# A change to a kernel

A Trainium2 kernel in raw Bass. Each change is traced through the code before it is run; then its result is given, and at the end why.

## The inputs

From the reference program:

~~~python
kernel_name = 'mk_adaln_attn_ffn_d2_seqx_r4_b45e8d'
~~~

The reference program's inputs, by name, type and shape:

~~~text
x: float32 [4, 512, 256]
cond_64: float32 [4, 64]
fside_16xSxS_0: float32 [16, 512, 512]
mask_BxS_bf1: bool [4, 512]
mask_BxS_bk0: bool [4, 512]
L0_cond_g_norm: float32 [256]
L0_cond_Wq: float32 [256, 1024]
L0_cond_Wkv: float32 [256, 128]
L0_cond_q_scale: float32 [64]
L0_cond_k_scale: float32 [64]
L0_cond_null_attn_bias: float32 [16]
L0_cond_w0: float32 [1, 256]
L0_cond_b0: float32 [256]
L0_cond_g0: float32 [256]
L0_cond_w1: float32 [256, 256]
L0_cond_b1: float32 [256]
L0_cond_g1: float32 [256]
L0_cond_w2: float32 [256, 16]
L0_cond_b2: float32 [16]
L0_cond_Wout: float32 [1024, 256]
L0_cond_g_out: float32 [256]
L0_attn_wq: float32 [256, 256]
L0_attn_wk: float32 [256, 256]
L0_attn_wv: float32 [256, 256]
L0_attn_wo: float32 [256, 256]
L0_cond2_wt: float32 [8, 256]
L0_cond2_wg: float32 [8, 64]
L0_cond2_w_gate: float32 [8, 256, 128]
L0_cond2_w_up: float32 [8, 256, 128]
L0_cond2_w_down: float32 [8, 128, 256]
L0_cond2_sw_gate: float32 [256, 256]
L0_cond2_sw_up: float32 [256, 256]
L0_cond2_sw_down: float32 [256, 256]
L0_ffn_w1_w: float32 [1024, 256]
L0_ffn_w1_s: float32 [1024]
L0_ffn_w2_w: float32 [1024, 256]
L0_ffn_w2_s: float32 [1024]
L0_ffn_h1_w: float32 [1024, 1024]
L0_ffn_h1_s: float32 [1024]
L0_ffn_h2_w: float32 [1024, 1024]
L0_ffn_h2_s: float32 [1024]
L0_ffn_w3_w: float32 [256, 1024]
L0_ffn_w3_s: float32 [256]
L1_cond_g_in: float32 [256]
L1_cond_null_attn_bias: float32 [16]
L1_cond_Wq: float32 [256, 1024]
L1_cond_Wkv: float32 [256, 128]
L1_cond_Wo: float32 [1024, 256]
L1_cond_g_out: float32 [256]
L1_attn_wq: float32 [256, 256]
L1_attn_bq: float32 [256]
L1_attn_wk: float32 [256, 256]
L1_attn_bk: float32 [256]
L1_attn_wv: float32 [256, 256]
L1_attn_bv: float32 [256]
L1_attn_wo: float32 [256, 256]
L1_attn_bo: float32 [256]
L1_cond2_wt: float32 [8, 256]
L1_cond2_wg: float32 [8, 64]
L1_cond2_w_gate: float32 [8, 256, 128]
L1_cond2_w_up: float32 [8, 256, 128]
L1_cond2_w_down: float32 [8, 128, 256]
L1_cond2_sw_gate: float32 [256, 256]
L1_cond2_sw_up: float32 [256, 256]
L1_cond2_sw_down: float32 [256, 256]
L1_ffn_attention_mask: float32 [4, 1, 1024, 1024]
L1_ffn_position_ids: int32 [4, 1024]
L1_ffn_router_w: float32 [256, 1]
L1_ffn_router_b: float32 [1]
L1_ffn_wq: float32 [256, 256]
L1_ffn_wk: float32 [256, 256]
L1_ffn_wv: float32 [256, 256]
L1_ffn_wo: float32 [256, 256]
L1_ffn_w1: float32 [256, 1024]
L1_ffn_w2: float32 [1024, 256]
L1_ffn_ln1: float32 [256]
L1_ffn_ln2: float32 [256]
~~~

## The kernel

This version passes the check below. Parts that the changes do not touch are left out, as marked.

~~~python
from contextlib import ExitStack
import numpy as np
import concourse.bass as bass
from concourse import mybir
ALU = mybir.AluOpType
ACT = mybir.ActivationFunctionType
AX = mybir.AxisListType
F32 = mybir.dt.float32
BF16 = mybir.dt.bfloat16
U8 = mybir.dt.uint8
F32R = mybir.dt.float32r
I32 = mybir.dt.int32
U32 = mybir.dt.uint32
P = 128
B = 4
S = 512
NT = S // P
D = 256
DC = D // P
# ... lines 20 to 22 left out
MC = INNER // P
# ... lines 24 to 57 left out
    def emptied(self, item):
        return self.free[self.at[item][0]]
    def take(self, engine, item):
        k, turn = self.at[item]
        engine.wait_ge(self.full[k], turn + 1)
        return self.banks[k]
# ... lines 64 to 71 left out
        ins = dve.bn_stats(st[:, t, :], src(t))
    link(ins)
    for t in range(tiles):
        ins = dve.bn_aggr(mv[:, t, :], st[:, t, :])
# ... lines 76 to 80 left out
SET = MC // SETS
def quarters(x):
    return x.rearrange("p t (j c) -> p t j c", j=4)
def cond_tiles(nc, ctx, layer):
    sb = lambda n, s, d=F32: ctx.enter_context(nc.sbuf_tensor(f"ca{layer}_" + n, s, d))
    if layer == 0:
        w = {"wq": sb("wq", [P, DC, INNER]), "wkv": sb("wkv", [P, DC, 2 * DH]), "wo": sb("wo", [P, MC, D])}
    else:
        room = sb("room", [P, 3 * NX * D])
        gate, up, down = (room[:, n * NX * D:(n + 1) * NX * D] for n in range(3))
        cut = lambda x, lo, n, rows: x[:, lo:lo + n].rearrange("p (r k) -> p r k", r=rows)
# ... lines 92 to 145 left out
        ins = dve.tensor_reduce(w["wn"][:, c, :].rearrange("p (j c) -> p j c", j=4)[:, :, 2 * s:2 * s + 2],
                                prod[:, 512 * s:512 * s + 512].rearrange("p (j e d) -> p j e d", j=4, d=DH), AX.X, ALU.add)
# ... lines 148 to 152 left out
    def take(which, *shape):
        n, o = int(np.prod(shape)), used[which]
        used[which] += n
        x = spare[which][:, o:o + n]
        return x if len(shape) == 1 else x.rearrange("p (a b) -> p a b", b=shape[1])
    r = {"h": take(0, NP, D), "hT": take(0, DC, NPOS), "pos": take(0, NP)}
    r.update({n: take(0, D) for n in ("w0", "b0", "g0", "b1", "g1")})
    r.update(w1=take(1, DC, D), w2=take(1, DC, H), tab=take(1, NPOS)[0:H], b2=take(1, 1)[0:H])
# ... lines 161 to 171 left out
def cond_attention(nc, env, w, layer, later=None, gated=None):
    L0 = layer == 0
    X, PS, ident, a, hTs = env["X"], env["PS"], env["ident"], env["dram"], env["hTs"]
    U = MC * NT
    N = B * U
    with ExitStack() as ctx:
        sb = lambda n, s, d=F32: ctx.enter_context(nc.sbuf_tensor(f"cb{layer}_" + n, s, d))
# ... lines 179 to 186 left out
        QT = (gated["room"] if L0 else sb("QT0", [P, MC, S]), sb("QT1", [P, MC, S]))
# ... lines 188 to 193 left out
        if L0:
            sc = sb("sc", [P, 3, 2, S])
            toep, sq, nr = sb("toep", [P, H, S]), sb("sq", [P, SET, S]), sb("nr", [P, S])
# ... lines 197 to 213 left out
        def first(v):
# ... lines 215 to 492 left out
        def vector_program(dve):
# ... lines 494 to 575 left out
            def biased(v):
# ... lines 577 to 580 left out
                for e in range(2):
                    k = place(2 * m + e)
                    dve.tensor_tensor_reduce(out=biases(v, e), in0=PS[:, 2 * (v % 2) + e, 0:n], in1=biases(v, e),
                                             scale=-1.0, scalar=sneg[:, b % 2, t, k:k + 1], op0=ALU.add, op1=ALU.min,
# ... lines 585 to 880 left out
        def scalar_program(act):
            def queries(b, m):
# ... lines 883 to 887 left out
                act.activation(sq[:, m % SET, :], PS[:, bank, :], ACT.Square).then_inc(sm["ca_sq"], 1)
                act.activation(QT[b % 2][:, m, :], PS[:, bank, :], ACT.Copy).then_inc(ring.emptied(("q", b, m)), 1)
            def key_root(b):
                act.wait_ge(sm["ca_ks"], b + 1)
                act.activation(ks[:, :], ks[:, :], ACT.Sqrt).then_inc(sm["ca_krt"], 1)
# ... lines 893 to 918 left out
            def null_exponential(b):
                act.wait_ge(sm["ca_pd"], b + 1)
                act.activation(pn[:, :, :], pn[:, :, :], ACT.Exp).then_inc(sm["ca_pn"], 1)
# ... lines 922 to 929 left out
            def out_root(b):
                act.wait_ge(sm["ca_ovar"], b + 1)
                act.activation(ove[:, :], ove[:, :], ACT.Sqrt).then_inc(sm["ca_ostd"], 1)
            def turn_x(b, c):
                bank = ring.take(act, ("x", b, c))
                act.activation(xnT(b, c), PS[:, bank, :], ACT.Copy,
                               scale=w["g_in"][:, c:c + 1]).then_inc(ring.emptied(("x", b, c)), 1)
            if not L0:
                turn_x(0, 1)
                act.wait_ge(sm["ca_var"], 1)
                act.activation(ve[:, (B - 1) * NT:], ve[:, (B - 1) * NT:], ACT.Sqrt).then_inc(sm["ca_std"], 1)
            def hidden_root(layer):
                act.wait_ge(sm["rp_var"], layer + 1)
                act.activation(r["ve"], r["ve"], ACT.Sqrt).then_inc(sm["rp_std"], 1)
            def hidden_units(layer):
                for t in range(NP):
                    act.wait_ge(sm["rp_norm"], layer * NP + t + 1)
                    act.activation(r["h"][:, t, :], r["h"][:, t, :], ACT.Silu,
                                   scale=r["rstd"][:, t:t + 1]).then_inc(sm["rp_silu"], 1)
# ... lines 949 to 952 left out
            if L0:
# ... lines 954 to 956 left out
                act.activation(r["xve"][:, 0:NT], r["xve"][:, 0:NT], ACT.Sqrt).then_inc(sm["xs_std"], 1)
                move_hidden(0)
                act.wait_ge(sm["cw_sum"], 1)
                act.activation(w["sc"][:, 2:3], w["sc"][:, 1:2], ACT.Sqrt).then_inc(sm["cw_root"], 1)
# ... lines 961 to 970 left out
                for m in range(SET, MC):
                    queries(0, m)
                    if m == MC - 2:
                        act.wait_ge(sm["xs_var"], 2)
                        act.activation(r["xve"][:, NT:2 * NT], r["xve"][:, NT:2 * NT], ACT.Sqrt).then_inc(sm["xs_std"], 1)
                act.wait_ge(sm["xs_var"], 3)
                act.activation(r["xve"][:, 2 * NT:], r["xve"][:, 2 * NT:], ACT.Sqrt).then_inc(sm["xs_std"], 1)
# ... lines 978 to 1017 left out
            for t in range(NT):
                project_out(B - 1, t)
                act.wait_ge(sm["ca_ovar"], B + t)
                act.activation(ove[:, t:t + 1], ove[:, t:t + 1], ACT.Sqrt).then_inc(sm["ca_ostd"], 1)
            bank = ring.take(act, ("h", B - 1, 1))
            act.activation(hTs[:, (B - 1) * DC + 1, :], PS[:, bank, :], ACT.Copy,
                           scale=w["g_out"][:, 1:2]).then_inc(ring.emptied(("h", B - 1, 1)), 1)
# ... lines 1025 to 1091 left out
HC = 4
# ... lines 1093 to 1095 left out
def gated_tiles(nc, ctx):
    sb = lambda n, s, d=F32: ctx.enter_context(nc.sbuf_tensor("ga_" + n, s, d))
    room = sb("room", [P, MC, S])
# ... lines 1099 to 1133 left out
def gated_attention(nc, env, w):
    X, PS, ident, hTs = env["X"], env["PS"], env["ident"], env["hTs"]
    UNITS = 2 * NT
    LAST = UNITS * GROUPS
    with ExitStack() as ctx:
        sb = lambda n, s, d=F32: ctx.enter_context(nc.sbuf_tensor("gb_" + n, s, d))
# ... lines 1140 to 1164 left out
        def tensor_program(pe):
# ... lines 1166 to 1320 left out
            def turn_factors(c):
# ... lines 1322 to 1325 left out
                ins.then_inc(ring.filled(("R", c)), 1)
# ... lines 1327 to 1390 left out
        def vector_program(dve):
# ... lines 1392 to 1488 left out
            def outputs(c):
                dve.wait_ge(sm["gt_O"], c + 1)
                ring.wait_emptied(dve, ("R", c))
# ... lines 1492 to 1534 left out
        def scalar_program(act):
# ... lines 1536 to 1568 left out
            def shifted(n):
                act.wait_ge(sm["gt_a"], n + 1)
                act.activation(aa[:, n % 3], aa[:, n % 3], ACT.Exp).then_inc(sm["gt_ae"], 1)
            def probabilities(n, i):
# ... lines 1573 to 1577 left out
                for e in range(2):
                    act.wait_ge(sm["gt_T"], 2 * (UNITS * n + i) + e + 1)
                    act.activation(pt[:, n % 2, g + e, t, :], PS[:, bank + e, :], ACT.Exp).then_inc(sm["gt_E"], 1)
# ... lines 1581 to 1585 left out
            def turn_factors(c):
# ... lines 1587 to 1589 left out
                act.activation(RS[:, :], PS[:, bank, :], ACT.Copy).then_inc(ring.emptied(("R", c)), 1)
# ... lines 1591 to 1617 left out
        def pool_program(pool):
# ... lines 1619 to 1663 left out
            def factors(n):
                c, o = n // 2, n % 2
                pool.wait_ge(sm["gt_aw"], n + 1)
                if c >= 2 and o == 0:
                    ring.wait_filled(pool, ("R", c - 2))
# ... lines 1669 to 1715 left out
NX = NE + 2
G = 64
DF = 1024
FC = DF // P
def load_small(sp, a, small, sm):
    sp.dma_start(small["cond"][:, :], a["cond_columns"]).then_inc(sm["ex_small"], 16)
    sp.dma_start(small["first"][:, :], a["c_first"]).then_inc(sm["ex_small"], 16)
    for layer in range(2):
        pre = f"L{layer}_cond2_"
        sp.dma_start(small["wt"][layer][:, :, :], a[pre + "wt"].rearrange("(c p) e -> p c e", p=P)).then_inc(sm["ex_small"], 16)
        sp.dma_start(small["wg"][layer][:, :], a[pre + "wg"]).then_inc(sm["ex_small"], 16)
def ffn_tiles(nc, ctx):
    sb = lambda n, s, d=F32: ctx.enter_context(nc.sbuf_tensor("ff_" + n, s, d))
    w = {"w1": sb("w1", [P, DC, DF]), "w2": sb("w2", [P, DC, DF]), "h1": sb("h1", [P, FC, DF]), "h2": sb("h2", [P, FC, DF]),
         "w3": sb("w3", [P, FC, D]), "s3": sb("s3", [P, D])}
# ... lines 1731 to 1733 left out
def load_ffn(sp, a, w, sm):
    for n in ("w1", "w2", "h1", "h2"):
        sp.dma_start(w[n + "_s"][:, :], a[f"L0_ffn_{n}_s"]).then_inc(sm["ff_in"], 16)
    for n, sem in (("w1", "ff_in"), ("w2", "ff_in"), ("h1", "ff_h1in"), ("h2", "ff_h2in"), ("w3", "ff_w3in")):
# ... lines 1738 to 1741 left out
KH = FC // 2
KSEL = S // 8
R = KSEL - 1
# ... lines 1745 to 1750 left out
TILES = 2 * NJ + NE - 1
PAIRS = (TILES + 1) // 2
WROW = 3 * D
# ... lines 1754 to 1767 left out
        bank = self.banks[len(self.at) % len(self.banks)]
# ... lines 1769 to 1776 left out
    def emptied(self, item):
        return self.sm[f"b_free{self.at[item][0]}"]
    def wait_filled(self, engine, item):
        bank, turn = self.at[item]
        engine.wait_ge(self.sm[f"b_full{bank}"], turn + 1)
    def wait_emptied(self, engine, item):
        bank, turn = self.at[item]
        engine.wait_ge(self.sm[f"b_free{bank}"], turn + 1)
    def take(self, engine, item):
        self.wait_filled(engine, item)
        return self.at[item][0]
# ... lines 1788 to 1803 left out
def first_experts(nc, env, later):
    X, PS, ident, a, small = env["X"], env["PS"], env["ident"], env["dram"], env["small"]
    with ExitStack() as ctx:
        sb = lambda n, s, d=F32: ctx.enter_context(nc.sbuf_tensor("eb0_" + n, s, d))
# ... lines 1808 to 1810 left out
        room = later["room"]
# ... lines 1812 to 1818 left out
        g1, g2, sa, ot = sb("g1", [P, FC, S]), sb("g2", [P, FC, S]), sb("sa", [P, 2, S]), sb("ot", [P, 2, D])
# ... lines 1820 to 1825 left out
        warm = sb("warm", [P, 2])
        column_at = sb("column_at", [P, TILES])
        cut = Cutter(flat(wf["h2"][:, :, :]))
# ... lines 1829 to 1833 left out
        cut = Cutter(const)
        tri32, iota, steps, tri8, own, column = cut(P), cut(P), cut(NJ), cut(NE, NE), cut(1), cut(2 * NJ)
        cut = Cutter(flat(sa[:, :, :]))
        slots, prod, over, before = cut(NJ, NE), cut(2, NJ, NE), cut(NE, NJ), cut(NE, NE)
# ... lines 1838 to 1840 left out
        cut = Cutter(flat(ot[:, :, :])[0:1])
# ... lines 1842 to 1845 left out
        cut = Cutter(flat(g1[:, :, :]))
# ... lines 1847 to 1867 left out
        with nc.Block() as block:
            def tensor_program(pe):
# ... lines 1870 to 1990 left out
                def hidden(b):
                    turned_y.wait_emptied(pe, (b, 0))
                    turned_y.wait_emptied(pe, (b, 1))
                    for m in range(FC):
                        for ring, name in ((gates, "w1"), (ups, "w2")):
                            bank = ring.put(pe, (name, b, m))
                            for c in range(DC):
                                ins = pe.matmul(PS[:, bank, :], wf[name][:, c, m * P:m * P + P], yT[:, c, :], start=(c == 0),
                                                stop=(c == DC - 1))
                            ins.then_inc(ring.filled((name, b, m)), 1)
# ... lines 2001 to 2035 left out
                def strassen(b, step):
                    turn = 2 * (2 * b + step - 1)
                    for x in range(2):
# ... lines 2039 to 2042 left out
                        for j in range(2):
                            if step == 1:
                                ups.wait_emptied(pe, ("w2", b, 2 * j + 1))
# ... lines 2046 to 2069 left out
                        for j in range(2):
                            if step == 1:
                                ups.wait_emptied(pe, ("w2", b, KH + 2 * j + 1))
# ... lines 2073 to 2145 left out
            def vector_program(dve):
                link, stats = Chain(dve, sm["mo_chain"]), Chain(dve, sm["cs_chain"])
                first = small["first"][:, :].unsqueeze(1).to_broadcast([P, NJ, NE])
# ... lines 2149 to 2210 left out
                def hot_tiles():
                    dve.tensor_tensor(Hq, iota[:, 0:TILES].unsqueeze(1).to_broadcast([P, 2 * NJ, TILES]),
                                      hi[:, :].unsqueeze(2).to_broadcast([P, 2 * NJ, TILES]), ALU.is_equal).then_inc(sm["mo_tile_hot"], 1)
# ... lines 2214 to 2281 left out
                def gated_half(m, half):
                    item = lambda name: (name, 0, m) if half else (name, "half", m)
                    bank = ups.take(dve, item("w2"))
                    gates.wait_emptied(dve, item("w1"))
                    dve.scalar_tensor_tensor(out=g1[:, m, half * HS:half * HS + HS], in0=PS[:, bank, 0:HS],
                                             scalar=wf["w2_s"][:, m:m + 1], in1=sa[:, m % 2, 0:HS], op0=ALU.mult,
                                             op1=ALU.mult).then_inc(ups.emptied(item("w2")), 1)
# ... lines 2289 to 2293 left out
                def gated_rows(b, m):
                    bank = ups.take(dve, ("w2", b, m))
                    gates.wait_emptied(dve, ("w1", b, m))
                    dve.scalar_tensor_tensor(out=g1[:, m, :], in0=PS[:, bank, :], scalar=wf["w2_s"][:, m:m + 1],
                                             in1=sa[:, m % 2, :], op0=ALU.mult, op1=ALU.mult).then_inc(ups.emptied(("w2", b, m)), 1)
# ... lines 2299 to 2301 left out
                def first_sums(b, step, j):
                    B_, part = halves(step, j)
                    n = group(b, 1, j)
                    if step == 1:
                        ups.wait_emptied(dve, ("w2", b, KH + 2 * j + 1))
# ... lines 2307 to 2413 left out
                dve.tensor_copy(cb, small["cond"][:, :].unsqueeze(2).to_broadcast([G, B, P])).then_inc(sm["mo_cond"], 1)
# ... lines 2415 to 2491 left out
            def scalar_program(act):
# ... lines 2493 to 2536 left out
                def silu_half(m, half):
                    item = lambda name, k: (name, 0, k) if half else (name, "half", k)
                    bank = gates.take(act, item("w1", m))
                    if m >= 2:
                        ups.wait_emptied(act, item("w2", m - 2))
                    elif half:
                        ups.wait_emptied(act, ("w2", "half", FC - 2 + m))
                    act.activation(sa[:, m % 2, 0:HS], PS[:, bank, 0:HS], ACT.Silu, scale=wf["w1_s"][:, m:m + 1])\
                       .then_inc(gates.emptied(item("w1", m)), 1)
# ... lines 2546 to 2548 left out
                def silu(b, m):
                    bank = gates.take(act, ("w1", b, m))
                    if m >= 2:
                        ups.wait_emptied(act, ("w2", b, m - 2))
                    act.activation(sa[:, m % 2, :], PS[:, bank, :], ACT.Silu, scale=wf["w1_s"][:, m:m + 1])\
                       .then_inc(gates.emptied(("w1", b, m)), 1)
                def gelus(step, x, i, half, values):
                    for m in range(2):
                        tile = KH * i + 2 * x + m
                        ins = act.activation((g2 if step == 1 else g1)[:, tile, HS * half:HS * half + HS],
                                             values[:, m * HS:m * HS + HS], ACT.Gelu,
                                             scale=wf[f"h{step}_s"][:, tile:tile + 1])
                    return ins
                def strassen(b, step):
                    for x in range(2):
                        n = group(b, step, x)
                        bank = gates.take(act, ("P1", n))
                        if step == 1:
                            ups.wait_emptied(act, ("w2", b, FC - 2 + x))
# ... lines 2568 to 2587 left out
                act.activation(lg, lg, ACT.Exp).then_inc(sm["mo_exp"], 1)
# ... lines 2589 to 2625 left out
                act.activation(done, done, ACT.Sqrt).then_inc(sm["cs_std"], 1)
# ... lines 2627 to 2719 left out
GB = B // 2
GJ = GB * NT
# ... lines 2722 to 2727 left out
def second_experts(nc, env, wr, sel, out):
    X, PS, ident, a, small, dyn = env["X"], env["PS"], env["ident"], env["dram"], env["small"], env["gathers"]
    with ExitStack() as ctx:
        sb = lambda n, s, d=F32: ctx.enter_context(nc.sbuf_tensor("eb1_" + n, s, d))
        sm = Sems(ctx, nc, SECOND_SEMS + BANK_SEMS + CHOICE_SEMS)
        x_rows, y_rows = env["x_rows"], env["y_rows"]
        room = sb("room", [P, NX * WROW])
        routed = room[:, 0:NE * WROW].rearrange("p (e c n) -> p e c n", c=3, n=D)
        shared = Cutter(room[:, NE * WROW:NX * WROW])
        sw = {"gate": shared(DC, 2, EW), "up": shared(DC, 2, EW), "down": shared(2, D)}
        xs, ms, ST, Y, rest = sel["xs"], sel["ms"], sel["ST"], sel["Y"], sel["rest"]
        xT, yT = sb("xT", [P, GB, DC, S]), sb("yT", [P, DC, S])
        xT2 = flat(sel["ST"][:, :, :]).rearrange("p (b c k) -> p b c k", b=GB, c=DC)
        x_of = lambda b: xT[:, b] if b < GB else xT2[:, b - GB]
# ... lines 2742 to 2747 left out
        lg, sc, pri, sc2 = (sb(n, [P, NJ, NE]) for n in ("lg", "sc", "pri", "sc2"))
        s12 = sb("s12", [P, 2, NJ, NE])
        mx, su, m1, m2, pm, rw = (sb(n, [P, NJ]) for n in ("mx", "su", "m1", "m2", "pm", "rw"))
# ... lines 2751 to 2757 stand in the diff
        L, Hq, Hd = cut(2 * NJ, P, dtype=BF16), cut(2 * NJ, TILES, dtype=BF16), cut(2 * NJ, 2, TILES, dtype=BF16)
        assert cut.used <= 2 * YG * D
        tri, ones = sb("tri", [P, P], BF16), sb("ones", [P, P], BF16)
        ZJ = 2 * NT
        A0, A1, A2 = (sb(n, [P, ZJ + NJ, NE], BF16) for n in ("A0", "A1", "A2"))
        passed, tile_of = sb("passed", [1, TILES, NE - 1]), sb("tile_of", [1, TILES])
        s1, s2 = s12[:, 0], s12[:, 1]
        M, pi = sb("M", [P, S]), sb("pi", [P, B, NT], I32)
        numbers, index = sb("numbers", [P, B * NT]), sb("index", [P, GB], U32)
        rrep, wb, junk = sb("rrep", [P, DC, P]), sb("wb", [P, S]), sb("junk", [P, 2, S])
        own = junk[:, 0, :].rearrange("p (t k) -> p t k", k=P)
        cut = Cutter(flat(junk[:, :, :]))
        slots, prod, over, before = cut(NJ, NE), cut(2, NJ, NE), cut(NE, NJ), cut(NE, NE)
        above, eq, rank, wc = (sb(n, [P, NT]) for n in ("above", "eq", "rank", "wc"))
        hots, A = sb("hots", [P, GB, NT, P]), sb("A", [P, NT, P])
        posf, f, n, r, rc = sb("posf", [P, B * NT]), *(sb(k, [P, B * NT, HD]) for k in ("f", "n", "r", "rc"))
        sq, hn, hnT = sb("sq", [P, D]), sb("hn", [P, 2, D]), sb("hnT", [P, 2, DC, P])
        ss, rr = sb("ss", [P, B]), sb("rr", [P, B])
        ta, tb = sb("ta", [P, 2, 2 * H, HD]), sb("tb", [P, 2, 2 * H, HD])
        qp, V = sb("qp", [P, 2 * H, 32]), sb("V", [R, GB, H, AV])
# ... lines 2778 to 2784 stand in the diff
        sT = cut(H, R)
        cut = Cutter(xq[:, :, :, :, :].rearrange("p a b c d -> p (a b c d)"))
        x1, oT, o = cut(GB, D), cut(DC, P), cut(D)
        part = lambda h: slice(KSEL * h, KSEL * h + KSEL)
        pair = lambda i: range(min(2, TILES - 2 * i))
        xg_turn = lambda k: len(range(k % XG, TILES, XG)) + k // XG + 1
# ... lines 2791 to 2794 left out
        gates, ups, back, late = (Turns(sm, uses, k) for k in ((2, 3), (4, 5), (0, 1), (0, 1, 2, 3, 4, 5, 6, 7)))
        wide = lambda v: v[:, :].unsqueeze(2).to_broadcast([P, NJ, NE])
        with nc.Block() as block:
            def tensor_program(pe):
# ... lines 2799 to 2805 left out
                def cond_logits():
                    bank = logit.put(pe, "cond")
                    pe.wait_ge(sm["mo_cond"], 1)
                    for b in range(B):
                        ins = pe.matmul(PS[:, bank, b * NE:b * NE + NE], cb[:, b, :], small["wg"][1][:, :], start=True, stop=True)
                    ins.then_inc(logit.filled("cond"), 1)
                def logits(b):
# ... lines 2813 to 2815 left out
                    for t in range(NT):
                        for c in range(DC):
                            ins = pe.matmul(PS[:, bank, t * NE:t * NE + NE], x_of(b)[:, c, t * P:t * P + P],
                                            small["wt"][1][:, c, :], start=(c == 0), stop=(c == DC - 1))
# ... lines 2820 to 2908 left out
                def chosen_rows(q):
                    bank = late.put(pe, ("xs", q))
                    pe.wait_ge(sm["rc_S"], GB * q + GB)
# ... lines 2912 to 2919 left out
                def mask_columns(q):
                    bank = late.put(pe, ("A", q))
                    pe.wait_ge(sm["rc_mask"], 16 * (q + 1))
                    for kt in range(NT):
                        ins = pe.transpose(PS[:, bank, kt * P:kt * P + P], M[:, kt * P:kt * P + P], ident)
                    ins.then_inc(late.filled(("A", q)), 1)
# ... lines 2926 to 2938 left out
                def turn_normed(q, k):
                    bank = late.put(pe, ("T", q, k))
                    pe.wait_ge(sm["rb_hn"], NORMS[q, k] + 1)
                    for c in range(DC):
                        ins = pe.transpose(PS[:, bank, c * P:c * P + P], hn[:, k, c * P:c * P + P], ident)
                    if k == 0:
                        if q == 0:
                            pe.wait_ge(wr["loaded"]["rw_in"], 16 * 15)
                        late.wait_emptied(pe, ("xs", q))
                        for h in range(GB):
                            ins = pe.matmul(PS[:, bank, D + h:D + h + 1], wr["last"][:, h, :], xs[:, q, D:D + 1], start=True,
                                            stop=True)
                    ins.then_inc(late.filled(("T", q, k)), 1)
# ... lines 2952 to 2975 left out
                def token_scores(q, pair):
                    groups = (2 * pair, 2 * pair + 1)
                    banks = [late.put(pe, ("S", q, gg)) for gg in groups]
                    if pair == 0:
                        for k in range(2):
                            late.wait_emptied(pe, ("qkT", q, k))
                    for ch in range(HC):
                        for gg, bank in zip(groups, banks):
                            rows = slice(32 * gg, 32 * gg + 32)
                            for h in range(GB):
                                ins = pe.matmul(PS[part(h), bank, ch * R:ch * R + R], qkT[rows, 0, ch, part(h)],
                                                qkT[rows, 1, ch, KSEL * h:KSEL * h + R], start=True, stop=True,
                                                tile_position=(32 * gg, KSEL * h))
                            if ch == HC - 1:
                                ins.then_inc(late.filled(("S", q, gg)), 1)
                def turn_probabilities(q):
                    for j in range(HC):
                        bank = late.put(pe, ("pT", q, j))
                        if j == 0:
                            pe.wait_ge(sm["rb_exp"], q + 1)
                        for i in range(HC):
                            ins = pe.transpose(PS[0:R, bank, i * P:i * P + P], sT[:, HC * j + i, :], ident)
                        ins.then_inc(late.filled(("pT", q, j)), 1)
                def mix_values(q):
                    bank = late.put(pe, ("av", q))
                    late.wait_emptied(pe, ("v", q))
                    if q == 0:
                        pe.wait_ge(sm["rb_zero"], 1)
                    for i in range(H):
                        if i % HC == 0:
                            late.wait_emptied(pe, ("pT", q, i // HC))
                        n = HC * (i % HC) + i // HC
                        for h in range(GB):
                            ins = pe.matmul(PS[part(h), bank, n * AV:n * AV + AV], pT[:, i, part(h)], V[:, h, n, :], start=True,
                                            stop=True, tile_position=(0, KSEL * h))
                    ins.then_inc(late.filled(("av", q)), 1)
                def turn_mixed(q):
                    bank = late.put(pe, ("oT", q))
                    late.wait_emptied(pe, ("av", q))
                    for c in range(DC):
                        ins = pe.transpose(PS[:, bank, c * P:c * P + P], o[:, c * P:c * P + P], ident)
                    ins.then_inc(late.filled(("oT", q)), 1)
                def token_out(q):
                    bank = late.put(pe, ("wo", q))
                    late.wait_emptied(pe, ("oT", q))
                    for c in range(DC):
                        ins = pe.matmul(PS[:, bank, 0:D], oT[:, c, :], wr["wo"][:, c, :], start=(c == 0), stop=(c == DC - 1))
                    ins.then_inc(late.filled(("wo", q)), 1)
                def hidden(q, k):
                    bank = late.put(pe, ("h1", q, k))
                    if k == 0:
                        late.wait_emptied(pe, ("T", q, 1))
                    for i in range(KH):
                        m = KH * k + i
                        for c in range(DC):
                            ins = pe.matmul(PS[:, bank, i * P:i * P + P], wr["w1"][:, c, m * P:m * P + P], hnT[:, 1, c, :],
                                            start=(c == 0), stop=(c == DC - 1))
                    ins.then_inc(late.filled(("h1", q, k)), 1)
                def processed(q):
                    bank = late.put(pe, ("h2", q))
# ... lines 3036 to 3042 stand in the diff
                    rows = slice(KSEL * h, KSEL * h + R)
                    for half in range(2):
                        bank = late.put(pe, ("sc", b, half))
# ... lines 3046 to 3101 left out
                turn_normed(0, 0)
# ... lines 3103 to 3107 left out
                mask_columns(0)
                chosen_mask(0)
                token_scores(0, 0)
                token_scores(0, 1)
                token_weights(3)
# ... lines 3113 to 3139 stand in the diff
                processed(1)
                back_to_rows(2)
                back_to_rows(3)
            def vector_program(dve):
                link, choose, tok = Chain(dve, sm["mo_chain"]), Chain(dve, sm["rc_chain"]), Chain(dve, sm["rb_chain"])
                first = small["first"][:, :].unsqueeze(1).to_broadcast([P, NJ, NE])
# ... lines 3146 to 3164 left out
                def pick(scores, top, chosen):
                    link(dve.tensor_reduce(top[:, :], scores, AX.X, ALU.max))
                    link(dve.tensor_tensor(pri[:, :, :], scores, wide(top), ALU.is_equal))
                    link(dve.tensor_tensor(pri[:, :, :], pri[:, :, :], first, ALU.mult))
# ... lines 3169 to 3207 left out
                def hot_tiles():
                    dve.tensor_tensor(Hq, iota[:, 0:TILES].unsqueeze(1).to_broadcast([P, 2 * NJ, TILES]),
                                      hi[:, :].unsqueeze(2).to_broadcast([P, 2 * NJ, TILES]), ALU.is_equal).then_inc(sm["mo_tile_hot"], 1)
# ... lines 3211 to 3302 left out
                def angles():
                    dve.wait_ge(sm["rc_pos"], 16 * B)
                    dve.wait_ge(wr["loaded"]["rw_in"], 16 * 15)
                    dve.tensor_copy(rrep[:, :, :], wr["router"][:, :].unsqueeze(2).to_broadcast([P, DC, P])).then_inc(sm["rc_rep"], 1)
                    tok(dve.tensor_copy(posf[:, :], pi[:, :, :].rearrange("p b t -> p (b t)")))
                    tok(dve.tensor_tensor(f[:, :, :], posf[:, :].unsqueeze(2).to_broadcast([P, B * NT, HD]),
                                          wr["inv"][:, :].unsqueeze(1).to_broadcast([P, B * NT, HD]), ALU.mult))
# ... lines 3310 to 3322 left out
                def rms(q, k):
                    rows_of = xs[:, q, 0:D] if k == 0 else x1[:, q, :]
                    i = NORMS[q, k]
                    tok(dve.tensor_tensor_reduce(out=sq[:, :], in0=rows_of, in1=rows_of, scale=1.0, scalar=0.0,
                                                 op0=ALU.mult, op1=ALU.add, accum_out=ss[:, i:i + 1]))
                    dve.tensor_scalar(ss[:, i:i + 1], ss[:, i:i + 1], 1 / D, 1e-6, ALU.mult, ALU.add).then_inc(sm["rb_ss"], 1)
                def normed(q, k):
# ... lines 3330 to 3333 left out
                    dve.tensor_scalar(hn[:, k, :], rows_of, rr[:, i:i + 1], None, ALU.mult).then_inc(sm["rb_hn"], 1)
                def turn_normed(q, k):
                    item = ("T", q, k)
                    bank = late.take(dve, item)
                    if k == 0:
                        j = GB * q * NT
                        dve.tensor_tensor(rest[:, j:j + GJ].rearrange("p (h t) -> p h t", h=GB),
                                          Y[:, j:j + GJ, D].rearrange("p (h t) -> p h t", h=GB),
                                          PS[:, bank, D:D + GB].unsqueeze(2).to_broadcast([P, GB, NT]), ALU.is_le)
                    for c in range(DC):
                        ins = dve.tensor_scalar(hnT[:, k, c, :], PS[:, bank, c * P:c * P + P],
                                                wr["ln2" if k else "ln1"][:, c:c + 1], None, ALU.mult)
                    ins.then_inc(late.emptied(item), 1)
                def rope(q):
                    item = ("qk", q)
                    bank = late.take(dve, item)
                    both = PS[:, bank, :].rearrange("p (h e d) -> p h e d", e=2, d=HD)
# ... lines 3351 to 3362 left out
                def token_scores(q):
                    for gg in range(HC):
                        item = ("S", q, gg)
                        bank = late.take(dve, item)
                        if gg == 0:
                            late.wait_emptied(dve, ("ms", q))
                        dve.scalar_tensor_tensor(out=sT[:, HC * gg:HC * gg + HC, :],
                                                 in0=PS[:, bank, 0:HC * R].rearrange("p (h r) -> p h r", r=R), scalar=0.25,
                                                 in1=ms[:, q, :].unsqueeze(1).to_broadcast([P, HC, R]), op0=ALU.mult,
                                                 op1=ALU.add).then_inc(late.emptied(item), 1)
                    late.wait_emptied(dve, item)
# ... lines 3374 to 3379 stand in the diff
                    inside = PS[:, bank, 0:H * AV].rearrange("p (h d) -> p h d", d=AV)
                    tok(dve.reciprocal(rden[:, :], inside[:, :, AD]))
                    dve.tensor_tensor(o[:, :].rearrange("p (h d) -> p h d", d=AD), inside[:, :, 0:AD],
                                      rden[:, :].unsqueeze(2).to_broadcast([P, H, AD]),
                                      ALU.mult).then_inc(late.emptied(item), 1)
                def token_out(q):
                    item = ("wo", q)
                    bank = late.take(dve, item)
                    dve.tensor_tensor(x1[:, q, :], PS[:, bank, 0:D], xs[:, q, 0:D],
                                      ALU.add).then_inc(late.emptied(item), 1)
                    late.wait_emptied(dve, item)
                def processed(q):
                    item = ("h2", q)
                    bank = late.take(dve, item)
                    dve.tensor_tensor(x2[:, :], PS[:, bank, 0:D], x1[:, q, :], ALU.add).then_inc(late.emptied(item), 1)
                    late.wait_emptied(dve, item)
                    dve.tensor_scalar(pc[:, :], x2[:, :], xs[:, q, D:D + 1], None, ALU.mult).then_inc(sm["rb_proc"], 1)
                def kept_rows(b):
                    for t in range(b * NT, b * NT + NT):
                        ins = dve.scalar_tensor_tensor(out=Y[:, t, 0:D], in0=Y[:, t, 0:D], scalar=rest[:, t:t + 1],
                                                       in1=X[:, t, :], op0=ALU.mult, op1=ALU.add)
                    tok(ins)
# ... lines 3402 to 3413 left out
                dve.tensor_copy(cb[:, :, :], small["cond"][:, :].unsqueeze(2).to_broadcast([G, B, P])).then_inc(sm["mo_cond"], 1)
# ... lines 3415 to 3475 left out
                turn_normed(0, 0)
# ... lines 3477 to 3488 left out
                token_scores(0)
                chosen_rows(1)
                rms(1, 0)
# ... lines 3492 to 3513 stand in the diff
                back_to_rows(2)
                back_to_rows(3)
            def scalar_program(act):
# ... lines 3517 to 3519 left out
                def exponential():
                    act.wait_ge(sm["mo_ready"], 1)
                    act.activation(lg[:, :, :], lg[:, :, :], ACT.Exp).then_inc(sm["mo_exp"], 1)
                def gate_copy(b, e):
# ... lines 3524 to 3527 left out
                    if b < GB:
                        act.activation(lk[:, e, :], PS[:, bank, :], ACT.Copy, scale=0.01)
                        ins = act.activation(gs[:, e, :], PS[:, bank, :], ACT.Relu, scale=0.99)
# ... lines 3531 to 3546 left out
                def copy_pair_gate(i):
# ... lines 3548 to 3551 left out
                    else:
                        ups.wait_emptied(act, ("up", GB - 1, 1))
# ... lines 3554 to 3567 left out
                def mask_columns(q):
                    item = ("A", q)
                    bank = late.take(act, item)
                    act.activation(A[:, :, :], PS[:, bank, :].rearrange("p (t r) -> p t r", t=NT),
                                   ACT.Copy).then_inc(late.emptied(item), 1)
# ... lines 3573 to 3576 left out
                def chosen_mask(q):
                    item = ("ms", q)
                    bank = late.take(act, item)
                    act.activation(ms[:, q, :], PS[:, bank, 0:R], ACT.Copy).then_inc(late.emptied(item), 1)
# ... lines 3581 to 3584 left out
                def root(q, k):
                    i = NORMS[q, k]
                    act.wait_ge(sm["rb_ss"], i + 1)
                    act.activation(ss[:, i:i + 1], ss[:, i:i + 1], ACT.Sqrt).then_inc(sm["rb_std"], 1)
                def token_values(q):
                    item = ("v", q)
                    bank = late.take(act, item)
                    act.activation(V[:, :, :, 0:AD].rearrange("p b h d -> p (b h) d"),
                                   PS[0:R, bank, :].rearrange("p (h d) -> p h d", d=AD),
# ... lines 3594 to 3598 left out
                        act.activation(qkT[:, k, :, :].rearrange("p c r -> p (c r)"), PS[:, bank, :],
                                       ACT.Copy).then_inc(late.emptied(item), 1)
                def token_exponential(q):
# ... lines 3602 to 3608 stand in the diff
                                       ACT.Copy).then_inc(late.emptied(item), 1)
                def turn_mixed(q):
                    item = ("oT", q)
# ... lines 3612 to 3625 stand in the diff
                gate_copy(0, 0)
                copy_x(3, 0)
                gate_copy(0, 1)
# ... lines 3629 to 3644 left out
                copy_shared(2)
                gate_copy(3, 0)
                copy_y(0)
# ... lines 3648 to 3653 stand in the diff
                token_values(0)
                copy_y(3)
                turn_queries(0)
                mask_columns(0)
                chosen_mask(0)
# ... lines 3659 to 3676 stand in the diff
                def leaky(b, e):
                    gates.wait_emptied(pool, ("gate", b, e))
                    pool.tensor_tensor(lk[:, e, :], lk[:, e, :], gs[:, e, :], ALU.add).then_inc(sm["mo_lk"], 1)
# ... lines 3680 to 3700 left out
                pool.tensor_tensor(Hd[:, :, 1, :], Hq, column.unsqueeze(2).to_broadcast([P, 2 * NJ, TILES]),
# ... lines 3702 to 3704 left out
                for k in range(TILES):
# ... lines 3706 to 3709 left out
                    if k == TILES // 2:
# ... lines 3711 to 3759 left out
    sb = lambda n, s, d=F32: ctx.enter_context(nc.sbuf_tensor("cc_" + n, s, d))
# ... lines 3761 to 3778 left out
def chunked_attention(nc, env, w):
    X, PS, ident, hTs = env["X"], env["PS"], env["ident"], env["hTs"]
    N = B * NT
    VW = 32
    with ExitStack() as ctx:
        sb = lambda n, s, d=F32: ctx.enter_context(nc.sbuf_tensor("cd_" + n, s, d))
# ... lines 3785 to 3799 left out
        with nc.Block() as block:
            @block.tensor
            def _(pe):
# ... lines 3803 to 3883 left out
                def finish(s):
# ... lines 3885 to 3889 left out
                    ins.then_inc(mixed.filled(("R", s)), 1)
# ... lines 3891 to 3963 left out
            def _(dve):
# ... lines 3965 to 4022 left out
                def finish(s):
# ... lines 4024 to 4028 left out
                    dve.tensor_tensor(ot, inside[:, :, 0:AD], rden[:, :].unsqueeze(2).to_broadcast([P, H, AD]),
                                      ALU.mult).then_inc(mixed.emptied(("R", s)), 1)
                    mixed.wait_emptied(dve, ("R", s))
# ... lines 4032 to 4103 left out
            def _(act):
# ... lines 4105 to 4110 left out
                def chunk_exponential(b):
                    act.wait_ge(sm["cc_isub"], b + 1)
                    act.activation(si[:, :, :, :], si[:, :, :, :], ACT.Exp).then_inc(sm["cc_iexp"], 1)
                def exponential(s):
                    act.wait_ge(sm["cc_sub"], s + 1)
                    act.activation(pr[:, s % 2], sc[:, s % 2], ACT.Exp).then_inc(sm["cc_exp"], 1)
# ... lines 4117 to 4148 left out
    sb = lambda n, s, d=F32: ctx.enter_context(nc.sbuf_tensor("rw_" + n, s, d))
    w = {n: sb(n, [P, DC, D]) for n in ("wq", "wk", "wv", "wo")}
    w.update(w1=sb("w1", [P, DC, DF]), w2=sb("w2", [P, FC, D]), ln1=sb("ln1", [P, DC]), ln2=sb("ln2", [P, DC]),
             router=sb("router", [P, DC]), router_b=sb("router_b", [P, 1]), ones=sb("ones", [P, S]),
             before=sb("before", [P, NT, S]), ranks=sb("ranks", [P, KSEL]), inv=sb("inv", [P, HD]),
             last=sb("last", [P, 2, P]))
# ... lines 4155 to 4176 left out
def program(nc, a, out):
    with ExitStack() as ctx:
        sb = lambda n, s, d=F32: ctx.enter_context(nc.sbuf_tensor(n, s, d))
        env = {"dram": a, "loads": Sems(ctx, nc, "rw_in kw_in gw_in ex_small"), "gathers": Sems(ctx, nc, GATHER_SEMS)}
        env["PS"] = ctx.enter_context(nc.psum_tensor("PS", [P, 8, 512], F32))
        env["X"] = sb("X", [P, B * NT, D])
        env["rel"] = nc.dram_tensor("rel_table", [H, NPOS], F32).ap()
        env["x_rows"] = nc.dram_tensor("x_rows", [TOKENS, D], F32).ap()
        env["y_rows"] = nc.dram_tensor("y_rows", [TILES * P, D], F32).ap()
        cI, cCm = sb("ident", [P, P]), sb("causal", [P, P])
        env.update(ident=cI[:, :], head_of=sb("head_of", [P, SETS, 32]), causal=cCm[:, :])
        env["small"] = {"cond": sb("ex_cond", [G, B]), "first": sb("ex_first", [P, NE]),
                        "wt": [sb(f"ex_wt{layer}", [P, DC, NE]) for layer in range(2)],
                        "wg": [sb(f"ex_wg{layer}", [G, NE]) for layer in range(2)]}
        with ExitStack() as hctx:
            env["hTs"] = hctx.enter_context(nc.sbuf_tensor("hTs", [P, B * DC, S], F32))
# ... lines 4193 to 4197 left out
        with ExitStack() as hctx:
            w = cond_tiles(nc, hctx, 1)
            first_experts(nc, env, w)
            env["hTs"] = hctx.enter_context(nc.sbuf_tensor("hTs1", [P, B * DC, S], F32))
# ... lines 4202 to 4204 left out
        with ExitStack() as lctx:
# ... lines 4206 to 4208 left out
            wr = routed_weights(nc, env, lctx)
# ... lines 4210 to 4296 left out
~~~

## The check

Each version is built for the chip and then run in the instruction-level simulator with its race detector on. The run must end, and the outputs must be finite and agree with the reference within bounds. A version can fail by a data race, a semaphore race, a deadlock, NaN or inf, wrong values, a read of memory that it has not written, or a refusal by the build. The simulator fills memory that was never written with NaN and refuses most reads of bytes that still belong to an earlier tile.

## Change 1, to the kernel above

~~~diff
--- before.py
+++ after.py
@@ -2751,7 +2751,7 @@
         w12, nt, base = sb("w12", [P, 2, NJ]), sb("nt", [P, NE]), sb("base", [P, NE])
         slot, hi, lo = (sb(n, [P, 2 * NJ]) for n in ("slot", "hi", "lo"))
         tile_at, row_at, slot_at = sb("tile_at", [1, TILES], I32), sb("row_at", [P, TILES], U32), sb("slot_at", [P, 2 * NJ], U32)
-        column_at, warm = sb("column_at", [P, TILES]), sb("warm", [P, 1])
+        column_at, warm = sb("column_at", [P, TILES]), sb("warm", [P, 4])
         cut = Cutter(const[:, :])
         tri32, iota, steps, tri8, own_row, column = cut(P), cut(P), cut(NJ), cut(NE, NE), cut(1), cut(2 * NJ)
         cut = Cutter(flat(yg[:, :, :]))
@@ -2778,7 +2778,7 @@
         mxs, pT, rden = sb("mxs", [P, H]), sb("pT", [R, H, P]), sb("rden", [P, H])
         x2, pc = sq, sb("pc", [P, D])
         cut = Cutter(flat(xT[:, 0]))
-        g = cut(FC, P)
+        g2 = (cut(FC, P), room[:, 0:FC * P].rearrange("p (m r) -> p m r", r=P))
         cut = Cutter(flat(xT[:, 1]))
         qkT = cut(2, HC, P)
         cut = Cutter(ys[:, :, :, :].rearrange("p a b c -> p (a b c)"))
@@ -3036,7 +3036,7 @@
                     for m in range(FC):
                         if m % KH == 0:
                             late.wait_emptied(pe, ("h1", q, m // KH))
-                        ins = pe.matmul(PS[:, bank, 0:D], g[:, m, :], wr["w2"][:, m, :], start=(m == 0), stop=(m == FC - 1))
+                        ins = pe.matmul(PS[:, bank, 0:D], g2[q][:, m, :], wr["w2"][:, m, :], start=(m == 0), stop=(m == FC - 1))
                     ins.then_inc(late.filled(("h2", q)), 1)
                 def back_to_rows(b):
                     q, h = b // GB, b % GB
@@ -3113,27 +3113,27 @@
                 chosen_rows(1)
                 turn_choice(1)
                 turn_normed(1, 0)
-                turn_probabilities(0)
                 queries_keys(1)
                 mask_columns(1)
-                mix_values(0)
+                turn_probabilities(0)
                 turn_queries(1)
                 chosen_mask(1)
+                token_scores(1, 0)
+                token_scores(1, 1)
+                mix_values(0)
                 token_values(1)
                 turn_mixed(0)
-                token_scores(1, 0)
-                token_scores(1, 1)
+                turn_probabilities(1)
                 token_out(0)
-                turn_probabilities(1)
+                mix_values(1)
+                turn_mixed(1)
                 turn_normed(0, 1)
-                mix_values(1)
+                token_out(1)
                 hidden(0, 0)
-                turn_mixed(1)
+                turn_normed(1, 1)
                 hidden(0, 1)
-                token_out(1)
+                hidden(1, 0)
                 processed(0)
-                turn_normed(1, 1)
-                hidden(1, 0)
                 hidden(1, 1)
                 back_to_rows(0)
                 back_to_rows(1)
@@ -3374,6 +3374,12 @@
                     tok(dve.tensor_reduce(mxs[:, :], sT[:, :, :], AX.X, ALU.max))
                     dve.tensor_tensor(sT[:, :, :], sT[:, :, :], mxs[:, :].unsqueeze(2).to_broadcast([P, H, R]),
                                       ALU.subtract).then_inc(sm["rb_sub"], 1)
+                def turn_probabilities(q):
+                    for j in (2, 3):
+                        item = ("pT", q, j)
+                        bank = late.take(dve, item)
+                        dve.tensor_copy(pT[:, HC * j:HC * j + HC, :].rearrange("p h r -> p (h r)"),
+                                        PS[0:R, bank, :]).then_inc(late.emptied(item), 1)
                 def mix_values(q):
                     item = ("av", q)
                     bank = late.take(dve, item)
@@ -3492,22 +3498,24 @@
                 normed(1, 0)
                 turn_normed(1, 0)
                 rope(1)
+                turn_probabilities(0)
+                kept_rows(0)
+                token_scores(1)
                 mix_values(0)
-                token_scores(1)
+                turn_probabilities(1)
                 token_out(0)
                 rms(0, 1)
+                mix_values(1)
                 normed(0, 1)
                 turn_normed(0, 1)
-                kept_rows(0)
-                mix_values(1)
-                kept_rows(1)
                 token_out(1)
                 rms(1, 1)
-                processed(0)
                 normed(1, 1)
                 turn_normed(1, 1)
+                kept_rows(1)
                 kept_rows(2)
                 kept_rows(3)
+                processed(0)
                 back_to_rows(0)
                 back_to_rows(1)
                 processed(1)
@@ -3602,7 +3610,7 @@
                     act.wait_ge(sm["rb_sub"], q + 1)
                     act.activation(sT[:, :, :], sT[:, :, :], ACT.Exp).then_inc(sm["rb_exp"], 1)
                 def turn_probabilities(q):
-                    for j in range(HC):
+                    for j in (0, 1):
                         item = ("pT", q, j)
                         bank = late.take(act, item)
                         act.activation(pT[:, HC * j:HC * j + HC, :].rearrange("p h r -> p (h r)"), PS[0:R, bank, :],
@@ -3612,14 +3620,16 @@
                     bank = late.take(act, item)
                     act.activation(oT[:, :, :].rearrange("p c r -> p (c r)"), PS[:, bank, 0:D],
                                    ACT.Copy).then_inc(late.emptied(item), 1)
+                def ready(k, function):
+                    act.activation(warm[:, k:k + 1], small["first"][:, 0:1], function, scale=0.0)
                 def hidden(q):
                     for k in range(2):
                         item = ("h1", q, k)
                         bank = late.take(act, item)
-                        act.activation(g[:, KH * k:KH * k + KH, :].rearrange("p m r -> p (m r)"), PS[:, bank, :],
+                        act.activation(g2[q][:, KH * k:KH * k + KH, :].rearrange("p m r -> p (m r)"), PS[:, bank, :],
                                        ACT.Gelu_apprx_tanh).then_inc(late.emptied(item), 1)
                 act.wait_ge(env["loads"]["ex_small"], 16 * 6)
-                act.activation(warm[:, :], small["first"][:, 0:1], ACT.Exp, scale=0.0)
+                act.activation(warm[:, 0:1], small["first"][:, 0:1], ACT.Exp, scale=0.0)
                 copy_x(0, 0)
                 copy_x(1, 0)
                 copy_x(2, 0)
@@ -3648,6 +3658,7 @@
                 gate_copy(3, 1)
                 copy_shared(3)
                 copy_y(1)
+                ready(1, ACT.Sqrt)
                 turn_choice(0)
                 copy_y(2)
                 root(0, 0)
@@ -3659,18 +3670,20 @@
                 turn_choice(1)
                 root(1, 0)
                 token_exponential(0)
+                mask_columns(1)
                 turn_probabilities(0)
-                mask_columns(1)
                 turn_queries(1)
                 chosen_mask(1)
+                token_exponential(1)
                 token_values(1)
                 turn_mixed(0)
-                token_exponential(1)
                 turn_probabilities(1)
+                ready(2, ACT.Sqrt)
                 root(0, 1)
                 turn_mixed(1)
+                root(1, 1)
+                ready(3, ACT.Gelu_apprx_tanh)
                 hidden(0)
-                root(1, 1)
                 hidden(1)
             def pool_program(pool):
                 table = a["L1_ffn_attention_mask"].rearrange("r (h k) -> (r h) k", k=S)
~~~

### Trace

1. Hunks in order.
- `warm` grows from `[P, 1]` to `[P, 4]`, 12 bytes per partition.
- `g` becomes the pair `g2`: the old cut of `xT[:, 0]`, and `room[:, 0:FC*P]`, with 8*128 = 1024 columns.
- PE `processed` reads `g2[q]`.
- The PE issue order is rewritten from `turn_probabilities(0)` to `hidden(1, 1)`. All items go through the 8-bank ring `late`.
- DVE gains `turn_probabilities(q)` for j = 2, 3, writing `pT`.
- The DVE call order changes: `token_scores(1)` precedes `mix_values(0)`, and `kept_rows` and `processed(0)` move.
- ACT `turn_probabilities` keeps j = 0, 1 and gains `ready`; `hidden` writes `g2[q]`.
- `warm[:, 0:1]` replaces the full write, and the ACT order changes, with three `ready` calls added.

2. Does `room[:, 0:1024]` still hold something live? It covers columns of `routed`, whose rows are `WROW = 3 * D` = 768 wide, so it holds expert 0 and 256 columns of expert 1. `shared` starts at `NE * WROW`, beyond it. ACT writes there only after `late.take(act, ("h1", 1, k))`, which a PE matmul increments late in PE's program. The Trainium skill's TensorE page says matmuls complete in program order, so earlier PE reads of the weights are over. The loops that read `routed` are left out; ACT's `copy_pair_gate` waits on `("up", GB - 1, 1)`, which suggests that they run much earlier. The printed lines raise no objection.

3. Can `processed(0)` after `hidden(1, 0)` read overwritten activations? `hidden(0)` writes `g2[0]` and `hidden(1)` writes `g2[1]`, which are different bytes. `processed(q)` waits `late.wait_emptied(pe, ("h1", q, m // KH))` at m = 0 and m = 4. The buffer split covers it.

4. Is `sT` safe with `token_scores(1)` moved up on DVE? PE `turn_probabilities(0)` transposes all 16 slices of `sT`, j = 0..3. DVE now calls `turn_probabilities(0)` first, which takes `("pT", 0, 3)`, the last group. Then `token_scores(1)` writes `sT`. The take of j = 3 closes this. ACT's exponential for q = 1 waits `rb_sub` >= 2, and PE waits `rb_exp` >= 2.

5. Is `pT` safe? ACT writes slices 0..7 of `pT` and DVE slices 8..15, so they are disjoint. For q = 1 both take items that PE fills after `mix_values(0)`, so the reads of q = 0 are complete. `mix_values` waits for all four items emptied, at i = 0, 4, 8, 12. The new operands are legal: PSUM to SBUF, fp32, `[R, 512]` on each side.

6. `V`, `o` and `oT`: ACT writes `V` for q = 1 after `("v", 1)`, put after `mix_values(0)`. DVE writes `o` for q = 1 after `("av", 1)`, put after `turn_mixed(0)`. ACT writes `oT` for q = 1 after `("oT", 1)`, put after `token_out(0)`. Each is ordered by its PE fill.

7. Deadlock in the ring? Number the puts from `queries_keys(1)`, taking one bank for it: qk 0, A 1, pT0 2-5, qkT 6-7, ms 8, S 9-12, av0 13, v1 14, oT0 15, pT1 16-19, wo0 20, av1 21, oT1 22, T(0,1) 23, wo1 24, h1(0,0) 25, T(1,1) 26, h1(0,1) 27, h1(1,0) 28, h2(0) 29, h1(1,1) 30. Each reuses the bank of the item 8 before: put 12 needs pT0 j = 2, which DVE empties before it takes S; put 16 needs ms; put 21 needs av0; put 27 needs pT1 j = 3; put 30 needs oT1. Each predecessor is emptied in an earlier call on its consumer. ACT takes A, pT0, qkT, ms, v, oT0, pT1, oT1, h1 in PE's order, and `token_exponential(1)` needs only S and `ms`. No cycle appears.

8. `hn` and `hnT`: both tiles are indexed by k, with no q. `hn[:, 1, :]` is rewritten by `normed(1, 1)`, after DVE took `("T", 0, 1)`, so PE has read it. What about `hnT`? PE `hidden(q, k)` reads `hnT[:, 1, c, :]` for every q and both k. DVE `turn_normed(q, 1)` writes `hnT[:, k, c, :]` with k = 1. So q = 0 and q = 1 share the same 256 columns.

9. Run that with the new PE order: `hidden(0, 0)`, `turn_normed(1, 1)`, `hidden(0, 1)`, `hidden(1, 0)`. PE fills `("T", 1, 1)` between the two halves of `hidden(0)`. DVE `turn_normed(1, 1)` does `bank = late.take(dve, item)`, then writes `hnT[:, 1, 0, :]` and `hnT[:, 1, 1, :]` with the rows of q = 1. Meanwhile `hidden(0, 1)` issues 4*2 = 8 matmuls with `hnT[:, 1, c, :]` as moving operand, still wanting q = 0.

10. Does anything hold the DVE write back until `hidden(0, 1)` is done? The DVE calls before it are `token_out(1)`, `rms(1, 1)`, `normed(1, 1)`; their takes are wo1, and wr chains with `root(1, 1)`; none names `("h1", 0, 1)`. ACT's `hidden(0)` comes after `root(1, 1)`, so DVE does not wait for it. In the other direction, `hidden(0, 1)` waits for `("T", q, 1)` only `if k == 0`, and its put waits for put 19 (pT1 j = 3), emptied long before. So the read and the write are unordered both ways. The removed order had `hidden(0, 1)` before `turn_normed(1, 1)`, and the fill of `("T", 1, 1)` then covered both reads.

11. Could either order be forced otherwise? `hidden(1, 0)` waits for `("T", 1, 1)` emptied, but stands after `hidden(0, 1)`. That wait orders only the later reads. The race stands.

12. Remaining places: `ready` writes `warm` columns 1..3, separate from column 0, reading `small["first"]` after the `ex_small` wait. `root(1, 1)` before `hidden(0)` needs `rb_ss` from `rms(1, 1)`, whose inputs come from wo1, put before h1. `kept_rows(0)` reads `rest` from `turn_normed(0, 0)`, earlier on DVE; waits for `Y` are left out.

13. Weighing: no build refusal and no cycle was found. The unordered pair is the DVE write of `hnT[:, 1]` in `turn_normed(1, 1)` and the PE read in `hidden(0, 1)`. It exists on every schedule, and wrong values in the second half of the hidden units could follow only after it. The forecast is a data race on SBUF.

Verdict before the run: it fails with a data race (chance of passing: 4 in 100).

### Result

The version failed with a data race.

~~~text
RaceCondition: Single-core race (core 0)
WRITE(eb1_hnT) without proper synchronization with prior op READ(eb1_hnT) which is PE instruction #7894, but this WRITE is only synchronized with PE instructions through #7887.
Prior Instruction I-27468 :  PE Matmult out=[dt.float32@PS_set+3968:[[4096, 128], [1, 128]]] in=[dt.float32@eb1_hnT_set+256:[[512, 128], [1, 128]], dt.float32@rw_w1_set+896:[[2048, 128], [1, 128]]] start_tensor_calc=True stop_tensor_calc=False tile_size=(128, 128) tile_position=(0, 0) 
Current Instruction I-28202 : DVE TensorScalarPtr wait:S[b_full6]>=21 out=[dt.float32@eb1_hnT_set+256:[[512, 128], [1, 128]]] in=[dt.float32@PS_set+3072:[[4096, 128], [1, 128]], dt.float32@rw_ln2_set:[[2, 128], [1, 1]]] op0=AluOpType.mult reverse0=False op1=AluOpType.bypass reverse1=False apply_transpose=False is_tensor_scalar_addr=False is_scalar_tensor_tensor=False is_tensor_tensor_scan=False negate_second_output=False 
~~~

## Trying a fix

Steps 8 to 10 found this fault. The write by I-28202, after its wait for b_full6 at 21, is `turn_normed(1, 1)` on DVE; the read by I-27468, PE #7894, is in `hidden(0, 1)`. Both use `eb1_hnT_set+256`, and the wait reaches only #7887. The fill must follow both halves' reads.

~~~diff
--- before.py
+++ after.py
@@ -3131,6 +3131,6 @@
                 token_out(1)
                 hidden(0, 0)
+                hidden(0, 1)
                 turn_normed(1, 1)
-                hidden(0, 1)
                 hidden(1, 0)
                 processed(0)
~~~

The fill of `("T", 1, 1)` now follows all reads of `hnT[:, 1]` for q = 0, so the DVE take covers them; `hidden(1, 0)` still waits for the new rows. Puts 26 and 27 swap: they need `("pT", 1, 2)` and `("pT", 1, 3)`, both emptied earlier by DVE, so no cycle arises. No space is added. The remaining risk is a hidden race over `room` or `Y`, whose users are partly left out. Chance of passing: 88 in 100.

The patched version passed the check.

The run confirms that filling `("T", 1, 1)` after `hidden(0, 1)` orders the write; the patched version was not run on a chip. "The fill must follow both halves' reads" is stricter than the rule: a slot of `hnT[:, 1]` per q would do too, and so would a DVE wait for the fill of `("h1", 0, 1)` before the write. The patch cures the fault and gives up the overlap of turning q = 1 on DVE with `hidden(0, 1)`; the other reorderings stay, none tested alone.

## Why change 1 failed

Of PE's own work, a fill covers only what was issued up to it; the rule comes from the code and the message. Before the change `hidden(0, 1)` stood ahead of `turn_normed(1, 1)`, so the fill covered its reads. The Trainium skill's big-picture page says that engines synchronize only through semaphores and that unsynced access to the same memory is a real hazard. A chip could therefore mix q = 1 rows into `hidden(0, 1)`; not run.

The trace in hindsight. Steps 8 to 10 decided it, and they hold: step 10 shows no wait in either direction. Its "wr chains" is a wrong name: `root` uses `rb_ss` and `rb_std`, and `wr` holds weights. The recount agrees: 2*128 = 256 shared columns and 4*2 = 8 matmuls in `hidden(0, 1)`.

Step 2 leaned on left-out loops over `routed`, step 7 assumed one bank for `queries_keys(1)`, and step 12 left the `Y` waits unseen. The patched version passes with only two PE calls swapped, so the check raised nothing on `room`, `sT`, `pT`, `kept_rows` or the ring in its patched order. No second fault showed.

To carry over. When a reordering moves a producer's fill ahead of remaining reads on the same engine, check each buffer the consumer writes after that fill: if the later reads use the same bytes, as they do here because the index lacks q, and no other wait orders them before the write, they have lost the order that the fill gave them.
